# A change to a kernel

A Trainium2 kernel in raw Bass for eight cores. Each change is traced through the code before it is run; then its result is given, and at the end why.

## The inputs

From the reference program:

~~~python
kernel_name = 'mk_sandwich_d1_jaxref_1024_8476a2'
~~~

The reference program's inputs, by name, type and shape, before any split over the cores:

~~~text
L0_attn_x: float32 [2, 8192, 1024]
L0_attn_wq: float32 [1024, 1024]
L0_attn_wk: float32 [1024, 1024]
L0_attn_wv: float32 [1024, 1024]
L0_attn_wg: float32 [1024, 1024]
L0_attn_wo: float32 [1024, 1024]
L0_ffn_gate_w: float32 [16, 1024]
L0_ffn_gate_b: float32 [16]
L0_ffn_We1: float32 [16, 1024, 512]
L0_ffn_be1: float32 [16, 512]
L0_ffn_We2: float32 [16, 512, 1024]
L0_ffn_be2: float32 [16, 1024]
L0_ffn_We3: float32 [16, 1024, 512]
L0_ffn_be3: float32 [16, 512]
L0_ffn_ws1: float32 [1024, 1024]
L0_ffn_bs1: float32 [1024]
L0_ffn_ws2: float32 [1024, 1024]
L0_ffn_bs2: float32 [1024]
L0_ffn_ws3: float32 [1024, 1024]
L0_ffn_bs3: float32 [1024]
~~~

## The kernel

This version passes the check below. Parts that the changes do not touch are left out, as marked.

~~~python
import numpy as np
import ml_dtypes
from contextlib import ExitStack
import concourse.bass as bass
import concourse.mybir as mybir
from concourse.bass_utils import run_bass_kernel_spmd
F32 = mybir.dt.float32
BF16 = mybir.dt.bfloat16
U32 = mybir.dt.uint32
I32 = mybir.dt.int32
AF = mybir.ActivationFunctionType
ALU = mybir.AluOpType
AX = mybir.AxisListType
NCORE = 8
B, S, D = 2, 8192, 1024
H, DH = 16, 64
TCORE = S * B // NCORE
NT = TCORE // 128
PRE = 3 * TCORE
NPT = PRE // 128
E, INTER = 16, 512
EPS = 1e-5
ROPE_BASE = 10000.0
SBUF_BASE = 16512
SBUF_END = 229376
WNAMES = ("wq", "wk", "wv", "wg", "wo")
XR = 6
OWN_CASTS, SHARED_CASTS = (0, 2, 4, 6, 8, 10), (1, 5, 9)
YR = 6
BIG = 1.0e30
NRT = TCORE * 2 // 256 + E - 1
NCOL = 2 * NRT
WROW = 12 * D
class Arena:
    def __init__(self, nc, base=SBUF_BASE):
        self.nc = nc
        self.off = base
        self.hi = base
    def alloc(self, name, shape, dtype, align=64):
        per_part = int(np.prod(shape[1:])) * mybir.dt.size(dtype)
        self.off = (self.off + align - 1) // align * align
        t = self.nc.alloc_sbuf_tensor_at(name, list(shape), dtype, offset=self.off)
        self.off += per_part
        self.hi = max(self.hi, self.off)
        assert self.off <= SBUF_END, f"SBUF overflow at {name}: {self.off}"
        return t
def build_nc():
    nc = bass.Bass("TRN2", target_bir_lowering=False)
    def din(name, shape, dt=F32):
        return nc.dram_tensor(name, list(shape), dt, kind="ExternalInput").ap()
    x_own = din("x_own", [TCORE, D])
    x_pre = din("x_pre", [PRE, D])
    w_in = {n: din(n, [128, 8, D]) for n in WNAMES}
    gate_w = din("gate_w", [128, 8, E])
    gate_b = din("gate_b", [128, E])
    wexp = din("wexp", [E * 128, 12, D])
    bexp = din("bexp", [E * 128, 8])
    be2 = din("be2", [E + 1, D])
    wshr = din("wshr", [128, 24, D])
    bs1, bs3 = din("bs1", [128, 8]), din("bs3", [128, 8])
    ident_in = din("ident_in", [128, 128], BF16)
    cos_own = din("cos_own", [128, NT, DH])
    sin_own = din("sin_own", [128, NT, DH])
    cos_pre_h = din("cos_pre", [128, NPT, DH], BF16)
    sin_pre_h = din("sin_pre", [128, NPT, DH], BF16)
    cmask_h = din("cmask", [128, 128], BF16)
    vdec_own_h = din("vdec_own", [128, NT, H])
    dec_own_h = din("dec_own", [128, NT, H])
    tri_h, one_h = din("tri", [128, 128], BF16), din("ones", [128, 128], BF16)
    iota_h, pcol_h = din("iota", [128, 128], BF16), din("pcol", [128, 1])
    order_h = din("order", [128, 2 * NT])
    below_h = din("below", [128, E, E])
    tileno_h, steps_h = din("tileno", [128, NRT]), din("steps", [128, 8])
    rev16_h = din("rev16", [128, E])
    rev4_h = din("rev4", [128, 4])
    vdec_h = din("vdec", [128, NPT, H])
    out_t = nc.dram_tensor("out", [TCORE, D], F32, kind="ExternalOutput").ap()
    x2d = nc.dram_tensor("x2d", [TCORE, D], BF16, kind="Internal").ap()
    wxbf = nc.dram_tensor("wxbf", [E * 128, WROW], BF16, kind="Internal").ap()
    wsbf = nc.dram_tensor("wsbf", [128, 24, D], BF16, kind="Internal").ap()
    ysc = nc.dram_tensor("ysc", [2 * TCORE, D], F32, kind="Internal").ap()
    xscr = nc.dram_tensor("xscr", [TCORE, D], F32, kind="Internal").ap()
    A = Arena(nc)
    ident = A.alloc("ident", [128, 128], BF16)
    tri_sb = A.alloc("tri_sb", [128, 128], BF16)
    one_sb = A.alloc("one_sb", [128, 128], BF16)
    iota_sb = A.alloc("iota_sb", [128, 128], BF16)
    pcol = A.alloc("pcol", [128, 1], F32)
    order_sb = A.alloc("order_sb", [128, 2 * NT], F32)
    below_sb = A.alloc("below_sb", [128, E, E], F32)
    tileno = A.alloc("tileno", [128, NRT], F32)
    steps = A.alloc("steps", [128, 8], F32)
    widx = A.alloc("widx", [128, NRT], U32)
    tokx = A.alloc("tokx", [128, NCOL], U32)
    ydst = A.alloc("ydst", [128, NCOL], U32)
    wgt = A.alloc("wgt", [128, 2, NT], F32)
    combine_fm = A.alloc("combine_fm", [E + 1, TCORE], BF16)
    gb_bcast = A.alloc("gb_bcast", [128, E], F32)
    bs1T = A.alloc("bs1T", [128, 8], F32)
    bs3T = A.alloc("bs3T", [128, 8], F32)
    be2_sb = A.alloc("be2_sb", [E + 1, D], BF16)
    gateT = A.alloc("gateT", [128, 8, E], BF16)
    bw = A.alloc("bw", [128, 3, 8], F32)
    Xln2_fm = A.alloc("Xln2_fm", [128, 8, TCORE], BF16)
    pre_top = A.off
    A.off = nc.lookup_mloc(Xln2_fm).addr
    cos_pre_sb = A.alloc("cos_pre_sb", [128, NPT, DH], BF16)
    sin_pre_sb = A.alloc("sin_pre_sb", [128, NPT, DH], BF16)
    vdec_sb = A.alloc("vdec_sb", [128, NPT, H], F32)
    k_pre = A.alloc("k_pre", [128, 2, D], BF16)
    v_pre = A.alloc("v_pre", [128, 2, D], BF16)
    assert A.off <= pre_top
    A.off = pre_top
    rev16 = A.alloc("rev16", [128, E], F32)
    rev4 = A.alloc("rev4", [128, 4], F32)
    mhalf = A.alloc("mhalf", [128, 1], F32)
# ... lines 117 to 151 left out
    def at(tile):
        return nc.lookup_mloc(tile).addr
    A.off = route_base
    GT = {n: A.alloc(f"gt_{n}", [128, NT, E], F32) for n in ("p", "s", "a", "b", "c", "d")}
    GS = {n: A.alloc(f"gs_{n}", [128, NT, 4], F32) for n in ("m1", "m2", "gs", "k", "w")}
    GC = {n: A.alloc(f"gc_{n}", [128, NT, 1], F32) for n in ("r", "m", "f")}
# ... lines 158 to 160 left out
    before = A.alloc("before", [128, 1 + NT, E], BF16)
# ... lines 162 to 180 left out
    assert A.off <= SBUF_END, A.off
    ws1 = nc.alloc_sbuf_tensor_at("ws1", [128, 8, D], BF16, offset=at(wT["wq"]))
    ws3 = nc.alloc_sbuf_tensor_at("ws3", [128, 8, D], BF16, offset=at(wT["wk"]))
    ws2 = nc.alloc_sbuf_tensor_at("ws2", [128, 8, D], BF16, offset=at(wT["wv"]))
    hs = nc.alloc_sbuf_tensor_at("hs", [128, 8, TCORE], BF16, offset=at(wT["wg"]))
    A.off = ffn_base
    wring = [A.alloc("wring0", [128, WROW], BF16), A.alloc("wring1", [128, WROW], BF16),
             nc.alloc_sbuf_tensor_at("wring2", [128, WROW], BF16, offset=at(ws1))]
    Xg = A.alloc("Xg", [128, 3, 2, D], BF16)
    XgT = A.alloc("XgT", [128, 2, 8, 256], BF16)
# ... lines 191 to 200 left out
    assert A.off <= at(hr)
    su_s = h1s.ap().rearrange("p a n -> p (a n)").rearrange("p (a n) -> p a n", n=512)
    pT = nc.alloc_psum_tensor("pT", [128, 8, 128], BF16)
    pA = nc.alloc_psum_tensor("pA", [128, 512], F32)
    pB = nc.alloc_psum_tensor("pB", [128, 512], F32)
    pQT = nc.alloc_psum_tensor("pQT", [128, 8, 128], BF16)
    pKT = nc.alloc_psum_tensor("pKT", [128, 8, 128], BF16)
    pS0 = nc.alloc_psum_tensor("pS0", [128, 512], F32)
    pS1 = nc.alloc_psum_tensor("pS1", [128, 512], F32)
    pO = nc.alloc_psum_tensor("pO", [128, 512], F32)
    pQT_f = pQT.ap().rearrange("p c n -> p (c n)").bitcast(F32)
    pKT_f = pKT.ap().rearrange("p c n -> p (c n)").bitcast(F32)
    UB = (pA[:, :], pB[:, :], pS0[:, :], pS1[:, :])
    SUP = ((pS0[:, :], pS1[:, :]), (pA[:, :], pB[:, :]))
    YBANK = (pO[:, :], pKT_f)
    PA, PS = (pA, pB), (pS0, pS1)
    pR = pQT_f
    ROT = ((pA[:, :], pB[:, :]), (pS0[:, :], pS1[:, :]), (pO[:, :], pKT_f))
    def bank_pair(t, k):
        return ROT[(7 * t + k) % 3]
# ... lines 221 to 225 left out
    out_tt = out_t.rearrange("(t p) d -> p t d", p=128)
    NX = NPT + NT
    PT = (pT, pQT)
    PR = (pO[:, :], pKT_f)
    tuse = {}
    for t in range(NT + 1):
        for what, tt in (("m", t - 1), ("x", t - 2), ("q", t), ("k", t), ("T", t + 1)):
            if 0 <= tt < NT:
                tuse[what, tt] = len(tuse) + 1
    tuse["x", NT - 1] = len(tuse) + 1
    with ExitStack() as ctx:
        def sem(name):
            return ctx.enter_context(nc.semaphore(name))
        s_ident, s_const, s_pre = sem("ld_ident"), sem("ld_const"), sem("ld_pretables")
        s_w = {n: sem(f"w_{n}") for n in WNAMES}
        s_gw, s_castb = sem("w_gate"), sem("cast_be2")
        s_x = tuple(sem(f"ld_x{i}") for i in range(XR))
        s_spill = tuple(sem(f"spill{i}") for i in range(XR))
        s_set, s_dv, s_pl = sem("dve_setup"), sem("dve_chain"), sem("pool_chain")
        s_bn, s_var, s_nmr, s_xln = sem("bn_done"), sem("ln_var"), sem("ln_nmr"), sem("xln_ready")
        s_xT, s_xfm = sem("xln_tr"), sem("xlnfm_ready")
        s_k0, s_kev0, s_kev1 = sem("k_half0"), sem("k_half0_read"), sem("k_half1_read")
        s_v0, s_vev0 = sem("v_half0"), sem("v_half0_read")
        s_pk, s_pv, s_rope, s_vev = sem("k_done"), sem("v_done"), sem("rope_done"), sem("v_ready")
        s_ps, s_rev = sem("pre_state"), sem("R_evicted")
        s_oq, s_ok, s_ov, s_og = sem("own_q"), sem("own_k"), sem("own_v"), sem("own_g")
        s_oqr, s_okr, s_ove, s_oge = sem("own_q_read"), sem("own_k_read"), sem("own_v_ready"), sem("own_g_read")
        s_qtm, s_ktm, s_gbf = sem("q_rotated"), sem("k_rotated"), sem("g_scaled")
        s_tb, s_tbe = sem("tbank_written"), sem("tbank_evicted")
        s_sc, s_msk, s_o, s_m = sem("scores"), sem("masked_ready"), sem("o_done"), sem("m_ready")
        s_st, s_rbd = sem("state_mm"), sem("R_bd_ready")
        s_wo, s_ap, s_u = sem("wo_done"), sem("ln2_applied"), sem("u_ready")
        s_bn2, s_var2, s_nmr2 = sem("ln2_bn"), sem("ln2_var"), sem("ln2_nmr")
        s_bn3, s_var3, s_nmr3, s_x2 = sem("ln3_bn"), sem("ln3_var"), sem("ln3_nmr"), sem("x2_tm")
        s_gl, s_gmx, s_gexp, s_comb = sem("gate_logits"), sem("gate_max"), sem("gate_exp"), sem("comb_ready")
        s_ct, s_cev = sem("comb_tr"), sem("combine_ready")
        s_xc, s_sc_ws, s_x2d = sem("expert_cast"), sem("shared_cast"), sem("x2_stored")
        s_ws = tuple(sem(f"ws{i}") for i in (1, 3, 2))
        s_su1, s_su3, s_sus, s_suev = sem("su_h1"), sem("su_h3"), sem("su_silu"), sem("su_ready")
        s_cho, s_rank, s_inv = sem("chosen_ready"), sem("rank_mm"), sem("invert_mm")
        s_hot, s_wix, s_tok = sem("hot_ready"), sem("widx_ready"), sem("tok_ready")
        s_wg = tuple(sem(f"wgather{i}") for i in range(3))
        s_xg = tuple(sem(f"xgather{i}") for i in range(3))
        s_xgT, s_xga, s_xgd = sem("xg_tr"), sem("xgT_half0"), sem("xgT_half1")
        s_u1, s_u3, s_sil, s_h = sem("up1"), sem("up3"), sem("silu_done"), sem("h_ready")
        s_y, s_ye0, s_ye1 = sem("y_mm"), sem("y_half0"), sem("y_half1")
        s_ysc = tuple(sem(f"y_scatter{i}") for i in range(4))
        s_z, s_zr, s_acc, s_yl = sem("z_mm"), sem("z_read"), sem("acc_ready"), tuple(sem(f"ld_y{i}") for i in range(YR))
        s_ul = tuple(sem(f"ld_u{i}") for i in range(8))
        s_bn4, s_var4, s_nmr4, s_ap4 = sem("ln4_bn"), sem("ln4_var"), sem("ln4_nmr"), sem("ln4_applied")
        s_out, s_ost = sem("out_ready"), tuple(sem(f"st_out{i}") for i in range(3))
        block = ctx.enter_context(nc.Block())
        @block.sync
        def _(sp):
            for i in range(3):
                sp.dma_start(out=xtile[:, i, :], in_=x_pre_t[:, i, :]).then_inc(s_x[i], 16)
            sp.dma_start(out=ident[:, :], in_=ident_in[:, :]).then_inc(s_ident, 16)
            sp.dma_start(out=cos_pre_sb[:, :, :], in_=cos_pre_h[:, :, :]).then_inc(s_pre, 16)
            sp.dma_start(out=sin_pre_sb[:, :, :], in_=sin_pre_h[:, :, :]).then_inc(s_pre, 16)
            sp.dma_start(out=vdec_sb[:, :, :], in_=vdec_h[:, :, :]).then_inc(s_pre, 16)
            for i in range(3, XR):
                sp.dma_start(out=xtile[:, i, :], in_=x_pre_t[:, i, :]).then_inc(s_x[i], 16)
            sp.dma_start(out=cos_own_sb[:, :, :], in_=cos_own[:, :, :]).then_inc(s_const, 16)
            sp.dma_start(out=sin_own_sb[:, :, :], in_=sin_own[:, :, :]).then_inc(s_const, 16)
            sp.dma_start(out=cmask_sb[:, :], in_=cmask_h[:, :]).then_inc(s_const, 16)
            sp.dma_start(out=vdo_sb[:, :, :], in_=vdec_own_h[:, :, :]).then_inc(s_const, 16)
            sp.dma_start(out=dco_sb[:, :, :], in_=dec_own_h[:, :, :]).then_inc(s_const, 16)
            sp.dma_start(out=gb_bcast[:, :], in_=gate_b[:, :]).then_inc(s_const, 16)
            sp.dma_start(out=tri_sb[:, :], in_=tri_h[:, :]).then_inc(s_const, 16)
            sp.dma_start(out=one_sb[:, :], in_=one_h[:, :]).then_inc(s_const, 16)
            sp.dma_start(out=iota_sb[:, :], in_=iota_h[:, :]).then_inc(s_const, 16)
            sp.dma_start(out=pcol[:, :], in_=pcol_h[:, :]).then_inc(s_const, 16)
            sp.dma_start(out=order_sb[:, :], in_=order_h[:, :]).then_inc(s_const, 16)
            sp.dma_start(out=below_sb[:, :, :], in_=below_h[:, :, :]).then_inc(s_const, 16)
            sp.dma_start(out=tileno[:, :], in_=tileno_h[:, :]).then_inc(s_const, 16)
            sp.dma_start(out=steps[:, :], in_=steps_h[:, :]).then_inc(s_const, 16)
            sp.dma_start(out=bs1T[:, :], in_=bs1[:, :]).then_inc(s_const, 16)
            sp.dma_start(out=bs3T[:, :], in_=bs3[:, :]).then_inc(s_const, 16)
            sp.dma_start(out=rev16[:, :], in_=rev16_h[:, :]).then_inc(s_const, 16)
            sp.dma_start(out=rev4[:, :], in_=rev4_h[:, :]).then_inc(s_const, 16)
            for i in range(XR, NPT + XR):
                sp.wait_ge(s_xln, i - XR + 1)
                src = x_pre_t[:, i, :] if i < NPT else x_own_t[:, i - NPT, :]
                sp.dma_start(out=xtile[:, i % XR, :], in_=src).then_inc(s_x[i % XR], 16)
            for t in range(NT):
                b = (NPT + t) % XR
                if t == NT - 2:
                    sp.wait_ge(s_sc_ws, 48)
                    sp.wait_ge(s_oq, 2 * NT)
                    sp.dma_start(out=ws1[:, :, :], in_=wsbf[:, 0:8, :]).then_inc(s_ws[0], 16)
                    sp.wait_ge(s_ok, 2 * NT)
                    sp.dma_start(out=ws3[:, :, :], in_=wsbf[:, 8:16, :]).then_inc(s_ws[1], 16)
                    sp.wait_ge(s_ov, 2 * NT)
                    sp.dma_start(out=ws2[:, :, :], in_=wsbf[:, 16:24, :]).then_inc(s_ws[2], 16)
                sp.wait_ge(s_x2, t + 1)
                sp.dma_start(out=x2d_t[:, t, :], in_=x2_bf[:, :]).then_inc(s_x2d, 16)
                sp.dma_start(out=xscr_t[:, t, :], in_=xtile[:, b, :]).then_inc(s_spill[b], 16)
                if t + XR < NT:
                    sp.wait_ge(s_spill[b], 16 * (t // XR + 1))
                    sp.dma_start(out=xtile[:, b, :], in_=x_own_t[:, t + XR, :]).then_inc(s_x[b], 16)
            for t in range(NT - XR, NT):
                sp.wait_ge(s_spill[(NPT + t) % XR], 16 * (t // XR + 1))
            def u_load(t):
                if t >= 8:
                    sp.wait_ge(s_out, t - 7)
                sp.dma_start(out=uring[:, (t + 4) % 8, :], in_=xscr_t[:, t, :]).then_inc(s_ul[t % 8], 16)
            sp.wait_ge(s_su3, 32)
            for t in range(4):
                u_load(t)
            for r in range(4):
                sp.wait_ge(s_ysc[r], 16 * ((NCOL - r + 3) // 4))
            for t in range(NT):
                if t >= YR:
                    sp.wait_ge(s_acc, t - YR + 1)
                sp.dma_start(out=ya[:, t % YR, :], in_=ysc_t[:, 0, t, :]).then_inc(s_yl[t % YR], 16)
                sp.dma_start(out=yb[:, t % YR, :], in_=ysc_t[:, 1, t, :]).then_inc(s_yl[t % YR], 16)
                if 2 <= t and t + 2 < NT:
                    u_load(t + 2)
            for k in range(3):
                sp.wait_ge(s_ost[k], 16 * len(range(k, NT, 3)))
        @block.gpsimd
        def _(pool):
            chain = [0]
            def wload(n):
                for c in range(2):
                    pool.dma_start(out=wT[n][:, 4 * c:4 * c + 4, :], in_=w_in[n][:, 4 * c:4 * c + 4, :]).then_inc(s_w[n], 16)
            def rsqrt(slot, done):
                pool.tensor_scalar(ve[:, slot, :], mv[:, slot, 1:2], EPS, None, ALU.add).then_inc(s_pl, 1)
                pool.wait_ge(s_pl, chain[0] + 1)
                pool.tensor_tensor(rstd[:, slot, :], ve[:, slot, :], mhalf[:, :], ALU.pow).then_inc(s_pl, 1)
                pool.wait_ge(s_pl, chain[0] + 2)
                chain[0] += 2
                pool.tensor_scalar(nmr[:, slot, :], mv[:, slot, 0:1], rstd[:, slot, :], -1.0, ALU.mult,
                                   ALU.mult).then_inc(done, 1)
            def ln1(i):
                pool.wait_ge(s_var, i + 1)
                if i >= 4:
                    pool.wait_ge(s_xln, i - 3)
                rsqrt(i % 4, s_nmr)
            wx3 = wxbf.rearrange("r (c d) -> r c d", d=D)
            def expert_cast(e):
                pool.dma_start(out=wx3[e * 128:(e + 1) * 128, :, :], in_=wexp[e * 128:(e + 1) * 128, :, :]).then_inc(s_xc, 16)
            wload("wk")
            wload("wv")
            pool.wait_ge(s_set, 3)
            for i in range(3):
                ln1(i)
            for n in ("wq", "wg", "wo"):
                wload(n)
            pool.dma_start(out=gateT[:, :, :], in_=gate_w[:, :, :]).then_inc(s_gw, 16)
            pool.dma_start(out=be2_sb[:, :], in_=be2[:, :]).then_inc(s_castb, 16)
            for i in range(3, NPT + 2):
                ln1(i)
                if i % 4 == 1 and i < 45:
                    expert_cast((i - 5) // 4)
            pool.wait_ge(s_const, 16 * 18)
            for t in range(NT + 1):
                if t + 2 < NT:
                    ln1(NPT + t + 2)
                if t > 0:
                    pool.wait_ge(s_var2, t)
                    if t > 2:
                        pool.wait_ge(s_ap, 2 * (t - 2))
                    rsqrt(4 + (t - 1) % 2, s_nmr2)
                    pool.wait_ge(s_var3, t)
                    if t > 2:
                        pool.wait_ge(s_x2, t - 2)
                    rsqrt(6 + (t - 1) % 2, s_nmr3)
                if t in OWN_CASTS:
                    expert_cast(10 + OWN_CASTS.index(t))
                elif t in SHARED_CASTS:
                    c = 8 * SHARED_CASTS.index(t)
                    pool.dma_start(out=wsbf[:, c:c + 8, :], in_=wshr[:, c:c + 8, :]).then_inc(s_sc_ws, 16)
                if t < NT:
                    pool.wait_ge(s_oge, 2 * t + 2)
                    if t > 0:
                        pool.wait_ge(s_m, 2 * t)
                    pool.tensor_tensor(g_bf.ap().rearrange("p (h d) -> p h d", d=DH),
                                       g_f.ap().rearrange("p (h d) -> p h d", d=DH),
                                       dco_sb[:, t, :][:, :, None].broadcast_to([128, H, DH]), ALU.mult).then_inc(s_gbf, 1)
            off = bass.IndirectOffsetOnAxis
            last_row, last_y = pool.to_reg(E * 128 - 1), pool.to_reg(2 * TCORE - 1)
            def weights(j):
                pool.indirect_dma_start(out=wring[j % 3][:, :], out_offset=None, in_=wxbf[:, :],
                                        in_offset=off(ap=widx[:, j:j + 1], axis=0),
                                        bounds_check=last_row, oob_is_err=False).then_inc(s_wg[j % 3], 16)
                pool.indirect_dma_start(out=bw[:, j % 3, :], out_offset=None, in_=bexp[:, :],
                                        in_offset=off(ap=widx[:, j:j + 1], axis=0),
                                        bounds_check=last_row, oob_is_err=False).then_inc(s_wg[j % 3], 16)
            def tokens(j):
                for a in range(2):
                    pool.indirect_dma_start(out=Xg[:, j % 3, a, :], out_offset=None, in_=x2d[:, :],
                                            in_offset=off(ap=tokx[:, 2 * j + a:2 * j + a + 1], axis=0)).then_inc(s_xg[j % 3], 16)
            pool.wait_ge(s_xc, 16 * E)
            pool.wait_ge(s_x2d, 16 * NT)
            for t in range(NT - XR, NT):
                pool.wait_ge(s_spill[(NPT + t) % XR], 16 * (t // XR + 1))
            pool.wait_ge(s_tok, 1)
            for j in range(2):
                weights(j)
                tokens(j)
            pool.wait_ge(s_su3, 32)
            weights(2)
            tokens(2)
            for j in range(NRT):
                if j + 3 < NRT:
                    pool.wait_ge(s_y, 4 * (j + 1))
                    pool.wait_ge(s_h, 4 * (j + 1))
                    pool.wait_ge(s_wg[j % 3], 32 * (j // 3 + 1))
# ... lines 435 to 437 left out
                for a in range(2):
# ... lines 439 to 441 left out
                    if n >= 4:
                        pool.wait_ge(s_ysc[n % 4], 16 * (n // 4))
                    pool.indirect_dma_start(out=ysc[:, :], out_offset=off(ap=ydst[:, n:n + 1], axis=0),
                                            in_=Yb[:, n % 4, :], in_offset=None,
                                            bounds_check=last_y, oob_is_err=False).then_inc(s_ysc[n % 4], 16)
# ... lines 447 to 452 left out
        def _(pe):
            pe.wait_ge(s_ident, 16)
            def tr8(src, bank):
                for ch in range(8):
                    last = pe.transpose(bank[:, ch, :], src[:, ch * 128:(ch + 1) * 128], ident[:, :])
                return last
            def half(wname, xf, bank, hf):
                for ch in range(8):
                    last = pe.matmul(bank, xf[:, ch * 128:(ch + 1) * 128],
                                     wT[wname][:, ch, hf * 512:(hf + 1) * 512], start=(ch == 0), stop=(ch == 7))
                return last
            def pre_T(i):
                pe.wait_ge(s_xln, i + 1)
                if i >= 2:
                    pe.wait_ge(s_xfm, i - 1)
                tr8(xln_bf[:, i % 2, :], PT[i % 2]).then_inc(s_xT, 1)
            def pre_S(i):
                pe.wait_ge(s_rope, i + 1)
                pe.wait_ge(s_vev, i + 1)
                for j in range(8):
                    last = pe.matmul(PR[j // 4][:, (j % 4) * 128:(j % 4 + 1) * 128],
                                     k_pre[:, i % 2, j * 128:(j + 1) * 128], v_pre[:, i % 2, j * 128:(j + 1) * 128],
                                     start=(i == 0 and j % 4 == 0), stop=(i == NPT - 1), skip_group_check=True)
                last.then_inc(s_ps, 1)
            pre_T(0)
# ... lines 478 to 502 left out
            def to_tbank(what, t, src, bank=pT):
                n = tuse[what, t]
                if n > 1:
                    pe.wait_ge(s_tbe, n - 1)
                else:
                    pe.wait_ge(s_xfm, NPT + 1)
                tr8(src, bank).then_inc(s_tb, 1)
            def wo_half(t, xf, hf):
                half("wo", xf, bank_pair(t + 1, 2)[hf], hf).then_inc(s_wo, 1)
            def attend(t):
                sb, ob = bank_pair(t, 5), bank_pair(t, 6)
                def scores(jj):
                    for j in range(4 * jj, 4 * jj + 4):
                        for r in range(2):
                            last = pe.matmul(sb[r][:, (j % 4) * 128:(j % 4 + 1) * 128], kT[r * 64:(r + 1) * 64, j, :],
                                             qT[r * 64:(r + 1) * 64, j, :], start=(j % 4 == 0), stop=True,
                                             skip_group_check=True)
                            if j % 4 == 3:
                                last.then_inc(s_sc, 1)
                def values(g4):
                    pe.wait_ge(s_msk, 4 * t + g4 + 1)
                    for jj in range(4):
                        h = 8 * (g4 // 2) + 2 * jj + g4 % 2
                        last = pe.matmul(ob[g4 // 2][:, (h % 8) * DH:(h % 8 + 1) * DH], masked[:, g4, jj * 128:(jj + 1) * 128],
                                         v_tm[:, h * DH:(h + 1) * DH], start=False, stop=True, skip_group_check=True)
                    last.then_inc(s_o, 1)
# ... lines 529 to 540 left out
                if t + 1 < NT:
                    for h in range(H):
                        j, r = h // 2, h % 2
                        last = pe.matmul(pR[r * 64:(r + 1) * 64, j * DH:(j + 1) * DH], k_tm[:, h * DH:(h + 1) * DH],
                                         v_tm[:, h * DH:(h + 1) * DH], start=(t == 0 and j == 0), stop=(t == NT - 2),
                                         skip_group_check=True)
                    last.then_inc(s_st, 1)
                values(2)
                values(3)
            for t in range(NT):
                xf = xlnfm[:, t % 2, :]
                pe.wait_ge(s_xfm, NPT + 1) if t == 0 else pe.wait_ge(s_tbe, tuse["T", t])
                for hf in range(2):
                    if t > 0:
                        pe.wait_ge(s_oge, 2 * t - 1 + hf)
                    else:
                        pe.wait_ge(s_kev0 if hf == 0 else s_kev1, NPT)
                    half("wq", xf, bank_pair(t, 0)[hf], hf).then_inc(s_oq, 1)
                if t > 0:
                    pe.wait_ge(s_m, 2 * t)
                    to_tbank("m", t - 1, m_tm)
                for hf in range(2):
                    if t > 0:
                        pe.wait_ge(s_msk, 4 * t - 1 + hf)
                    else:
                        pe.wait_ge(s_vev0 if hf == 0 else s_vev, NPT)
                    half("wk", xf, bank_pair(t, 1)[hf], hf).then_inc(s_ok, 1)
                if t > 1:
                    pe.wait_ge(s_x2, t - 1)
                    to_tbank("x", t - 2, x2_bf)
                if t > 0:
                    pe.wait_ge(s_tbe, tuse["m", t - 1])
                    wo_half(t - 1, mT.ap().rearrange("p c n -> p (c n)"), 0)
                    wo_half(t - 1, mT.ap().rearrange("p c n -> p (c n)"), 1)
                pe.wait_ge(s_qtm, t + 1)
                to_tbank("q", t, q_tm)
                for hf in range(2):
                    pe.wait_ge(s_oqr, 2 * t + 1 + hf)
                    half("wv", xf, bank_pair(t, 3)[hf], hf).then_inc(s_ov, 1)
                pe.wait_ge(s_ktm, t + 1)
                to_tbank("k", t, k_tm)
                for hf in range(2):
                    pe.wait_ge(s_okr, 2 * t + 1 + hf)
                    half("wg", xf, bank_pair(t, 4)[hf], hf).then_inc(s_og, 1)
                if t + 1 < NT:
                    pe.wait_ge(s_xln, NPT + t + 2)
                    to_tbank("T", t + 1, xln_bf[:, (t + 1) % 2, :])
                if t == 0:
                    pe.wait_ge(s_rev, 4)
                attend(t)
            pe.wait_ge(s_m, 2 * NT)
            to_tbank("m", NT - 1, m_tm)
            pe.wait_ge(s_x2, NT - 1)
            to_tbank("x", NT - 2, x2_bf)
            pe.wait_ge(s_tbe, tuse["m", NT - 1])
            wo_half(NT - 1, mT.ap().rearrange("p c n -> p (c n)"), 0)
            wo_half(NT - 1, mT.ap().rearrange("p c n -> p (c n)"), 1)
            def logits(t):
                for ch in range(8):
                    last = pe.matmul(pKT_f[:, t * E:(t + 1) * E], Xln2_fm[:, ch, t * 128:(t + 1) * 128], gateT[:, ch, :],
                                     start=(ch == 0), stop=(ch == 7))
                return last
            def shared_up(c):
                blk, o = divmod(c, 8)
                if c >= 2:
                    pe.wait_ge(s_suev, c - 1)
                for w, bank, done in ((ws1, SUP[c % 2][0], s_su1), (ws3, SUP[c % 2][1], s_su3)):
                    for ch in range(8):
                        last = pe.matmul(bank, w[:, ch, o * 128:(o + 1) * 128], Xln2_fm[:, ch, blk * 512:(blk + 1) * 512],
                                         start=(ch == 0), stop=(ch == 7))
                    last.then_inc(done, 1)
            pe.wait_ge(s_ws[0], 16)
            pe.wait_ge(s_ws[1], 16)
            pe.wait_ge(s_tbe, tuse["x", NT - 2])
            shared_up(0)
            pe.wait_ge(s_ap, 2 * NT)
            shared_up(1)
            pe.wait_ge(s_gw, 16)
            for t in range(NT - 1):
                logits(t)
            pe.wait_ge(s_x2, NT)
            to_tbank("x", NT - 1, x2_bf)
            shared_up(2)
            pe.wait_ge(s_tbe, tuse["x", NT - 1])
            logits(NT - 1).then_inc(s_gl, 1)
            for c in range(3, 10):
                shared_up(c)
            pe.wait_ge(s_cho, 1)
            flat = "p t e -> p (t e)"
            pe.matmul(pO[:, 0:NT * E], tri_sb[:, :], chosen.ap().rearrange(flat), start=True, stop=False)
            pe.matmul(pO[:, 0:NT * E], one_sb[:, :], before[:, 0:NT, :].rearrange(flat), start=False, stop=True)
            pe.matmul(pO[:, NT * E:NT * E + E], one_sb[:, :], before[:, NT, :], start=True, stop=True).then_inc(s_rank, 1)
            pe.wait_ge(s_comb, 1)
            for k, bank in enumerate((pT, pQT)):
                for tt in range(8):
                    last = pe.transpose(bank[0:E + 1, tt, :], comb_t[:, 8 * k + tt, :], ident[:, :])
                last.then_inc(s_ct, 1)
            for c in range(10, 18):
                shared_up(c)
            pe.wait_ge(s_hot, 1)
            for q in range(2 * NT):
                last = pe.matmul(pKT_f[:, 0:2 * NCOL], rowhot[:, q, :], colval[:, q, :, :].rearrange("p v n -> p (v n)"),
                                 start=(q == 0), stop=(q == 2 * NT - 1))
            last.then_inc(s_inv, 1)
            for c in range(18, 32):
                shared_up(c)
            def tokens_T(j):
                pe.wait_ge(s_xg[j % 3], 32 * (j // 3 + 1))
                if j > 0:
                    pe.wait_ge(s_xga, j)
                    pe.wait_ge(s_xgd, j)
                for a, bank in enumerate((pT, pQT)):
                    tr8(Xg[:, j % 3, a, :], bank).then_inc(s_xgT, 1)
            pe.wait_ge(s_cev, 2)
            tokens_T(0)
            for j in range(NRT):
                w = wring[j % 3]
                pe.wait_ge(s_wg[j % 3], 32 * (j // 3 + 1))
                pe.wait_ge(s_xga, j + 1)
                pe.wait_ge(s_xgd, j + 1)
                for p2 in range(2):
                    if j > 0:
                        pe.wait_ge(s_h, 4 * j - 2 + 2 * p2)
                    else:
                        pe.wait_ge(s_suev, 32)
                    for v, done in ((0, s_u1), (1, s_u3)):
                        for ii in range(2):
                            for ch in range(8):
                                c0 = v * 4 * D + ch * INTER + (2 * p2 + ii) * 128
                                last = pe.matmul(UB[2 * p2 + v][:, ii * 256:(ii + 1) * 256], w[:, c0:c0 + 128],
                                                 XgT[:, j % 2, ch, :], start=(ch == 0), stop=(ch == 7))
                        last.then_inc(done, 1)
                if j + 1 < NRT:
                    tokens_T(j + 1)
                pe.wait_ge(s_h, 4 * (j + 1))
                for a in range(2):
                    for dh in range(2):
                        if 2 * j + a > 0:
                            pe.wait_ge(s_ye0 if dh == 0 else s_ye1, 2 * j + a)
                        else:
                            pe.wait_ge(s_tok, 1)
                        for ich in range(4):
                            c0 = 8 * D + ich * D + dh * 512
                            last = pe.matmul(YBANK[dh], hr[:, j % 2, ich, a * 128:(a + 1) * 128], w[:, c0:c0 + 512],
                                             start=(ich == 0), stop=(ich == 3))
                        last.then_inc(s_y, 1)
            pe.wait_ge(s_ws[2], 16)
            pe.wait_ge(s_castb, 16)
            for t in range(NT):
                for hf in range(2):
                    n = 2 * t + hf
                    if n >= 4:
                        pe.wait_ge(s_zr, n - 3)
                    bank = UB[n % 4]
                    for ch in range(8):
                        pe.matmul(bank, hs[:, ch, t * 128:(t + 1) * 128], ws2[:, ch, hf * 512:(hf + 1) * 512],
                                  start=(ch == 0), stop=False)
                    pe.matmul(bank, combine_fm[:, t * 128:(t + 1) * 128], be2_sb[:, hf * 512:(hf + 1) * 512],
                              start=False, stop=True).then_inc(s_z, 1)
        @block.scalar
        def _(act):
            act.wait_ge(s_set, 3)
            def ln1(i):
                act.wait_ge(s_nmr, i + 1)
                if i >= 2:
                    act.wait_ge(s_xT, i - 1) if i <= NPT + 2 else act.wait_ge(s_tb, tuse["T", i - 2 - NPT])
                act.activation(xln_bf[:, i % 2, :], xtile[:, i % XR, :], AF.Identity,
                               bias=nmr[:, i % 4, :], scale=rstd[:, i % 4, :]).then_inc(s_xln, 1)
            def pre_xfm(i):
                act.wait_ge(s_xT, i + 1)
                if i >= 2:
                    act.wait_ge(s_pv, i - 1)
                act.activation(xlnfm[:, i % 2, :].rearrange("p (c n) -> p c n", n=128), PT[i % 2][:, :, :],
                               AF.Identity).then_inc(s_xfm, 1)
            ln1(0)
            ln1(1)
            pre_xfm(0)
            for i in range(NPT):
                pre_xfm(i + 1)
                ln1(i + 2)
            def shared_silu(c):
                act.wait_ge(s_su1, c + 1)
                if c >= 2:
                    act.wait_ge(s_suev, c - 1)
                act.activation(su_s[:, c % 2, :], SUP[c % 2][0], AF.Silu, bias=bs1T[:, c % 8:c % 8 + 1]).then_inc(s_sus, 1)
            def from_tbank(what, t, dst):
                act.wait_ge(s_tb, tuse[what, t])
                act.activation(dst, pT[:, :, :], AF.Identity).then_inc(s_tbe, 1)
            for t in range(NT + 1):
                if t > 0:
                    if t > 1:
                        act.wait_ge(s_wo, 2 * (t - 1))
                    from_tbank("m", t - 1, mT[:, :, :])
                if 0 < t and t + 1 < NT:
                    ln1(NPT + t + 1)
                if t > 1:
# ... lines 737 to 760 left out
                if t > 0:
                    act.wait_ge(s_nmr3, t)
                    if t > 1:
                        act.wait_ge(s_tb, tuse["x", t - 2])
                        act.wait_ge(s_x2d, 16 * (t - 1))
                    act.activation(x2_bf[:, :], xtile[:, (NPT + t - 1) % XR, :], AF.Identity,
                                   bias=nmr[:, 6 + (t - 1) % 2, :], scale=rstd[:, 6 + (t - 1) % 2, :]).then_inc(s_x2, 1)
# ... lines 768 to 773 left out
            def tokens_T(j):
                act.wait_ge(s_xgT, 2 * j + 1)
                if j >= 2:
                    act.wait_ge(s_u3, 2 * (j - 1))
                act.activation(XgT[:, j % 2, :, 0:128], pT[:, :, :], AF.Identity).then_inc(s_xga, 1)
# ... lines 779 to 806 left out
        def _(dve):
            chain = [0]
            def link(inst):
                inst.then_inc(s_dv, 1)
                chain[0] += 1
            def settle():
                dve.wait_ge(s_dv, chain[0])
# ... lines 814 to 817 left out
            def moments(halves, slot, count, s_bnx, s_varx):
                dve.bn_stats(bnb[:, slot, 0:6], halves[0])
                dve.bn_stats(bnb[:, slot, 6:12], halves[1]).then_inc(s_bnx, 1)
                dve.wait_ge(s_bnx, count)
                dve.bn_aggr(mv[:, slot, :], bnb[:, slot, :]).then_inc(s_varx, 1)
            def ln1(i):
                dve.wait_ge(s_x[i % XR], 16 * (i // XR + 1))
                if i >= 4:
                    dve.wait_ge(s_nmr, i - 3)
                moments((xtile[:, i % XR, 0:512], xtile[:, i % XR, 512:1024]), i % 4, i + 1, s_bn, s_var)
            rA = ropeA.ap().rearrange("p (h s d) -> p h s d", s=2, d=32)
            rB = ropeB.ap().rearrange("p (h s d) -> p h s d", s=2, d=32)
            def turn(k, bank, cos_sb, sin_sb, i):
                c8 = cos_sb[:, i, :].rearrange("p (s d) -> p s d", s=2)[:, None, :, :].broadcast_to([128, 8, 2, 32])
                s8 = sin_sb[:, i, :].rearrange("p (s d) -> p s d", s=2)[:, None, :, :].broadcast_to([128, 8, 2, 32])
                pv = bank.rearrange("p (h s d) -> p h s d", s=2, d=32)
                dve.tensor_tensor(rA[:, 8 * k:8 * k + 8, :, :], pv, c8, ALU.mult)
                return dve.tensor_tensor(rB[:, 8 * k:8 * k + 8, :, :], pv[:, :, ::-1, :], s8, ALU.mult)
            def scaled_v(k, dst, bank, dec):
                return dve.tensor_tensor(dst[:, k * 512:(k + 1) * 512].rearrange("p (h d) -> p h d", d=DH),
                                         bank.rearrange("p (h d) -> p h d", d=DH),
                                         dec[:, 8 * k:8 * k + 8][:, :, None].broadcast_to([128, 8, DH]), ALU.mult)
            def pre_rope(i):
                for k, (done, freed) in enumerate(((s_k0, s_kev0), (s_pk, s_kev1))):
                    dve.wait_ge(done, i + 1)
                    if k == 0 and i > 0:
                        dve.wait_ge(s_rope, i)
                    turn(k, PA[k][:, :], cos_pre_sb, sin_pre_sb, i).then_inc(freed, 1)
                dve.wait_ge(s_kev1, i + 1)
                dve.tensor_add(k_pre[:, i % 2, :], ropeA[:, :], ropeB[:, :]).then_inc(s_rope, 1)
            def pre_v(i):
                for k, (done, freed) in enumerate(((s_v0, s_vev0), (s_pv, s_vev))):
                    dve.wait_ge(done, i + 1)
                    scaled_v(k, v_pre[:, i % 2, :], PS[k][:, :], vdec_sb[:, i, :]).then_inc(freed, 1)
# ... lines 852 to 870 left out
            def own_rope(t, pair, done, freed, dst, ready, before):
                for k in range(2):
                    dve.wait_ge(done, 2 * t + 1 + k)
                    if k == 0 and before is not None:
                        dve.wait_ge(before[0], before[1])
                    turn(k, pair[k], cos_own_sb, sin_own_sb, t).then_inc(freed, 1)
                dve.wait_ge(freed, 2 * t + 2)
                dve.tensor_add(dst[:, :], ropeA[:, :], ropeB[:, :]).then_inc(ready, 1)
            cm4 = cmask_sb[:, :][:, None, :].broadcast_to([128, 4, 128])
            for t in range(NT + 1):
                if t < NT:
                    if t > 0:
                        dve.wait_ge(s_tb, tuse["q", t - 1])
                    own_rope(t, bank_pair(t, 0), s_oq, s_oqr, q_tm, s_qtm, (s_ktm, t) if t > 0 else (s_rope, NPT))
                    if t + 2 < NT:
                        ln1(NPT + t + 2)
                    if t > 0:
                        dve.wait_ge(s_st, t)
                        dve.wait_ge(s_tb, tuse["k", t - 1])
                    own_rope(t, bank_pair(t, 1), s_ok, s_okr, k_tm, s_ktm, (s_qtm, t + 1))
                if t > 0:
                    wo = bank_pair(t, 2)
# ... lines 893 to 896 left out
                if t < NT:
                    if t > 0:
                        dve.wait_ge(s_o, 4 * t)
                    for k in range(2):
                        dve.wait_ge(s_ov, 2 * t + 1 + k)
                        scaled_v(k, v_tm[:, :], bank_pair(t, 3)[k], vdo_sb[:, t, :]).then_inc(s_ove, 1)
                if t > 0:
# ... lines 904 to 913 left out
                def mask(g4):
                    dve.wait_ge(s_sc, 4 * t + g4 + 1)
                    dve.tensor_tensor(masked[:, g4, :].rearrange("p (h n) -> p h n", n=128),
                                      sb[g4 % 2].rearrange("p (h n) -> p h n", n=128), cm4, ALU.mult).then_inc(s_msk, 1)
# ... lines 918 to 926 left out
                for k in range(2):
                    dve.wait_ge(s_o, 4 * t + 2 * k + 2)
                    if k == 0 and t > 0:
                        dve.wait_ge(s_tb, tuse["m", t - 1])
                    dve.tensor_tensor(m_tm[:, k * 512:(k + 1) * 512], ob[k], g_bf[:, k * 512:(k + 1) * 512],
                                      ALU.mult).then_inc(s_m, 1)
            def shared_h(c):
                blk, o = divmod(c, 8)
                dve.wait_ge(s_sus, c + 1)
                dve.wait_ge(s_su3, c + 1)
                dve.scalar_tensor_tensor(hs[:, o, blk * 512:(blk + 1) * 512], SUP[c % 2][1], bs3T[:, o:o + 1],
                                         su_s[:, c % 2, :], ALU.add, ALU.mult).then_inc(s_suev, 1)
# ... lines 939 to 941 left out
            def v4(tile):
                return tile.ap().rearrange("p t (g e) -> p t g e", g=4)
            def col(tile, n):
                return tile[:, :, :].broadcast_to([128, NT, n])
            def col4(tile):
                return tile.ap()[:, :, :, None].broadcast_to([128, NT, 4, 4])
            def step(inst):
                link(inst)
                settle()
            def first_max(src, n, rev, eq, one):
                step(dve.tensor_reduce(TM[:, :, 0], src, AX.X, ALU.max))
                step(dve.tensor_tensor(eq, src, col(TM, n), ALU.is_equal))
                step(dve.tensor_tensor(eq, eq, rev, ALU.mult))
                step(dve.tensor_reduce(TF[:, :, 0], eq, AX.X, ALU.max))
                step(dve.tensor_tensor(one, col(TF, n), rev, ALU.is_equal))
# ... lines 957 to 1032 left out
            step(dve.tensor_scalar(col_i[:, :, :], slot_i[:, :, :], 7, None, ALU.arith_shift_right))
            dve.tensor_copy(row_f[:, :], row_i.ap().rearrange("p k t -> p (k t)"))
            step(dve.tensor_copy(col_f[:, :], col_i.ap().rearrange("p k t -> p (k t)")))
            dve.tensor_tensor(colhot[:, :, :], iota_sb[:, 0:NCOL][:, None, :].broadcast_to([128, 2 * NT, NCOL]),
                              col_f[:, :, None].broadcast_to([128, 2 * NT, NCOL]), ALU.is_equal)
# ... lines 1038 to 1065 left out
            def tokens_T(j):
                dve.wait_ge(s_xgT, 2 * j + 2)
                if j >= 2:
                    dve.wait_ge(s_u3, 2 * (j - 1))
                dve.tensor_copy(XgT[:, j % 2, :, 128:256], pQT[:, :, :]).then_inc(s_xgd, 1)
            tokens_T(0)
            for j in range(NRT):
                for ich in range(4):
                    n = 4 * j + ich
                    dve.wait_ge(s_sil, n + 1)
                    dve.wait_ge(s_u3, 2 * j + ich // 2 + 1)
                    if ich == 0 and j >= 2:
                        dve.wait_ge(s_y, 4 * (j - 1))
                    dve.scalar_tensor_tensor(hr[:, j % 2, ich, :], UB[2 * (ich // 2) + 1][:, (ich % 2) * 256:(ich % 2 + 1) * 256], bw[:, j % 3, 4 + ich:5 + ich],
# ... lines 1080 to 1111 left out
def _tables(core):
# ... lines 1113 to 1116 left out
    def rope_tabs(positions):
        th = positions[:, :, None] * inv[None, None, :]
        cos = np.cos(th)
        cos = np.concatenate([cos, cos], axis=2)
        sin = np.sin(th)
        sin_signed = np.concatenate([-sin, sin], axis=2)
        return cos.astype(np.float32), sin_signed.astype(np.float32)
# ... lines 1124 to 1137 left out
    order = np.arange(2 * NT, dtype=np.float32) - 64.0
    below = (np.arange(E)[None, :] < np.arange(E)[:, None]).astype(np.float32)
    def rows(a, dt=np.float32):
        return np.ascontiguousarray(np.broadcast_to(np.asarray(a, dtype=dt)[None], (128,) + np.shape(a)))
    return dict(cos_own=cos_o, sin_own=sin_o, cos_pre=cos_p, sin_pre=sin_p,
# ... lines 1143 to 1146 left out
                rev16=np.tile(np.arange(E, 0, -1, dtype=np.float32), (128, 1)),
                rev4=np.tile(np.arange(4, 0, -1, dtype=np.float32), (128, 1)), vdec=np.ascontiguousarray(vdec),
                ident_in=np.eye(128, dtype=ml_dtypes.bfloat16))
def _by_input(w):
    w = np.asarray(w)
    return np.ascontiguousarray(w.T.reshape(8, 128, w.shape[0]).transpose(1, 0, 2))
def _rows8(w):
    return np.asarray(w).reshape(8, 128, D).transpose(1, 0, 2)
def _bias_rows(b):
    return np.asarray(b).reshape(E, 4, 128).transpose(0, 2, 1).reshape(E * 128, 4)
def _expert_rows(w1, w3, w2):
    def by_row(w, n):
        return np.asarray(w).reshape(E, n, 128, -1).transpose(0, 2, 1, 3).reshape(E * 128, 4 * D)
    return np.ascontiguousarray(np.concatenate([by_row(w1, 8), by_row(w3, 8), by_row(w2, 4)], axis=1)).reshape(E * 128, 12, D)
_NC_CACHE = {}
def kernel(L0_attn_x, L0_attn_wq, L0_attn_wk, L0_attn_wv, L0_attn_wg, L0_attn_wo,
# ... lines 1163 to 1165 left out
    X = np.ascontiguousarray(np.asarray(L0_attn_x, dtype=np.float32))
    shared = dict(
# ... lines 1168 to 1172 left out
        be2=np.ascontiguousarray(np.concatenate([np.asarray(L0_ffn_be2), np.asarray(L0_ffn_bs2).reshape(1, D)])),
        wshr=np.ascontiguousarray(np.concatenate([_rows8(L0_ffn_ws1), _rows8(L0_ffn_ws3), _rows8(L0_ffn_ws2)], axis=1)),
        bs1=np.ascontiguousarray(np.asarray(L0_ffn_bs1).reshape(8, 128).T),
        bs3=np.ascontiguousarray(np.asarray(L0_ffn_bs3).reshape(8, 128).T),
# ... lines 1177 to 1199 left out
~~~

## The check

Each version is built for the chip and then run in the instruction-level simulator with its race detector on. The run must end, and the outputs must be finite and agree with the reference within bounds. A version can fail by a data race, a semaphore race, a deadlock, NaN or inf, wrong values, a read of memory that it has not written, or a refusal by the build. The simulator fills memory that was never written with NaN and refuses most reads of bytes that still belong to an earlier tile.

## Change 1, to the kernel above

~~~diff
--- before.py
+++ after.py
@@ -25,7 +25,6 @@
 SBUF_END = 229376
 WNAMES = ("wq", "wk", "wv", "wg", "wo")
 XR = 6
-OWN_CASTS, SHARED_CASTS = (0, 2, 4, 6, 8, 10), (1, 5, 9)
 YR = 6
 BIG = 1.0e30
 NRT = TCORE * 2 // 256 + E - 1
@@ -77,7 +76,6 @@
     out_t = nc.dram_tensor("out", [TCORE, D], F32, kind="ExternalOutput").ap()
     x2d = nc.dram_tensor("x2d", [TCORE, D], BF16, kind="Internal").ap()
     wxbf = nc.dram_tensor("wxbf", [E * 128, WROW], BF16, kind="Internal").ap()
-    wsbf = nc.dram_tensor("wsbf", [128, 24, D], BF16, kind="Internal").ap()
     ysc = nc.dram_tensor("ysc", [2 * TCORE, D], F32, kind="Internal").ap()
     xscr = nc.dram_tensor("xscr", [TCORE, D], F32, kind="Internal").ap()
     A = Arena(nc)
@@ -259,8 +257,8 @@
         s_bn3, s_var3, s_nmr3, s_x2 = sem("ln3_bn"), sem("ln3_var"), sem("ln3_nmr"), sem("x2_tm")
         s_gl, s_gmx, s_gexp, s_comb = sem("gate_logits"), sem("gate_max"), sem("gate_exp"), sem("comb_ready")
         s_ct, s_cev = sem("comb_tr"), sem("combine_ready")
-        s_xc, s_sc_ws, s_x2d = sem("expert_cast"), sem("shared_cast"), sem("x2_stored")
-        s_ws = tuple(sem(f"ws{i}") for i in (1, 3, 2))
+        s_xc, s_x2d = sem("expert_cast"), sem("x2_stored")
+        s_ws13, s_ws2 = tuple(sem(f"ws13_{i}") for i in range(4)), sem("ws2")
         s_su1, s_su3, s_sus, s_suev = sem("su_h1"), sem("su_h3"), sem("su_silu"), sem("su_ready")
         s_cho, s_rank, s_inv = sem("chosen_ready"), sem("rank_mm"), sem("invert_mm")
         s_hot, s_wix, s_tok = sem("hot_ready"), sem("widx_ready"), sem("tok_ready")
@@ -309,14 +307,6 @@
                 sp.dma_start(out=xtile[:, i % XR, :], in_=src).then_inc(s_x[i % XR], 16)
             for t in range(NT):
                 b = (NPT + t) % XR
-                if t == NT - 2:
-                    sp.wait_ge(s_sc_ws, 48)
-                    sp.wait_ge(s_oq, 2 * NT)
-                    sp.dma_start(out=ws1[:, :, :], in_=wsbf[:, 0:8, :]).then_inc(s_ws[0], 16)
-                    sp.wait_ge(s_ok, 2 * NT)
-                    sp.dma_start(out=ws3[:, :, :], in_=wsbf[:, 8:16, :]).then_inc(s_ws[1], 16)
-                    sp.wait_ge(s_ov, 2 * NT)
-                    sp.dma_start(out=ws2[:, :, :], in_=wsbf[:, 16:24, :]).then_inc(s_ws[2], 16)
                 sp.wait_ge(s_x2, t + 1)
                 sp.dma_start(out=x2d_t[:, t, :], in_=x2_bf[:, :]).then_inc(s_x2d, 16)
                 sp.dma_start(out=xscr_t[:, t, :], in_=xtile[:, b, :]).then_inc(s_spill[b], 16)
@@ -376,8 +366,8 @@
             pool.dma_start(out=be2_sb[:, :], in_=be2[:, :]).then_inc(s_castb, 16)
             for i in range(3, NPT + 2):
                 ln1(i)
-                if i % 4 == 1 and i < 45:
-                    expert_cast((i - 5) // 4)
+                if i % 5 == 3 and 3 < i < 45:
+                    expert_cast((i - 8) // 5)
             pool.wait_ge(s_const, 16 * 18)
             for t in range(NT + 1):
                 if t + 2 < NT:
@@ -391,11 +381,18 @@
                     if t > 2:
                         pool.wait_ge(s_x2, t - 2)
                     rsqrt(6 + (t - 1) % 2, s_nmr3)
-                if t in OWN_CASTS:
-                    expert_cast(10 + OWN_CASTS.index(t))
-                elif t in SHARED_CASTS:
-                    c = 8 * SHARED_CASTS.index(t)
-                    pool.dma_start(out=wsbf[:, c:c + 8, :], in_=wshr[:, c:c + 8, :]).then_inc(s_sc_ws, 16)
+                if t < NT and t % 2 == 0:
+                    expert_cast(8 + t // 2)
+                if t == NT - 1:
+                    pool.wait_ge(s_oq, 2 * NT)
+                    pool.wait_ge(s_ok, 2 * NT)
+                    for c in range(4):
+                        cs = slice(c * 256, (c + 1) * 256)
+                        pool.dma_start(out=ws1[:, :, cs], in_=wshr[:, 0:8, cs]).then_inc(s_ws13[c], 16)
+                        pool.dma_start(out=ws3[:, :, cs], in_=wshr[:, 8:16, cs]).then_inc(s_ws13[c], 16)
+                if t == NT:
+                    pool.wait_ge(s_ov, 2 * NT)
+                    pool.dma_start(out=ws2[:, :, :], in_=wshr[:, 16:24, :]).then_inc(s_ws2, 16)
                 if t < NT:
                     pool.wait_ge(s_oge, 2 * t + 2)
                     if t > 0:
@@ -602,6 +599,8 @@
                 return last
             def shared_up(c):
                 blk, o = divmod(c, 8)
+                if c < 8 and c % 2 == 0:
+                    pe.wait_ge(s_ws13[c // 2], 32)
                 if c >= 2:
                     pe.wait_ge(s_suev, c - 1)
                 for w, bank, done in ((ws1, SUP[c % 2][0], s_su1), (ws3, SUP[c % 2][1], s_su3)):
@@ -609,8 +608,6 @@
                         last = pe.matmul(bank, w[:, ch, o * 128:(o + 1) * 128], Xln2_fm[:, ch, blk * 512:(blk + 1) * 512],
                                          start=(ch == 0), stop=(ch == 7))
                     last.then_inc(done, 1)
-            pe.wait_ge(s_ws[0], 16)
-            pe.wait_ge(s_ws[1], 16)
             pe.wait_ge(s_tbe, tuse["x", NT - 2])
             shared_up(0)
             pe.wait_ge(s_ap, 2 * NT)
@@ -684,7 +681,7 @@
                             last = pe.matmul(YBANK[dh], hr[:, j % 2, ich, a * 128:(a + 1) * 128], w[:, c0:c0 + 512],
                                              start=(ich == 0), stop=(ich == 3))
                         last.then_inc(s_y, 1)
-            pe.wait_ge(s_ws[2], 16)
+            pe.wait_ge(s_ws2, 16)
             pe.wait_ge(s_castb, 16)
             for t in range(NT):
                 for hf in range(2):
~~~

### Trace

1. The diff, in order.
- `OWN_CASTS, SHARED_CASTS` and the DRAM tensor `wsbf` go.
- `s_sc_ws` and the three `s_ws` go; four `s_ws13` and one `s_ws2` come.
- On SP, the block at `t == NT - 2` goes: waits on `s_sc_ws`, `s_oq`, `s_ok`, `s_ov`, and three loads into `ws1`, `ws3`, `ws2`.
- On GpSimd, the expert casts in the prefix loop move to `i % 5 == 3`.
- In the own loop, expert casts run on even `t`; at `t == NT - 1` eight cast loads go into `ws1`/`ws3`; at `t == NT` one goes into `ws2`.
- On PE, `shared_up` waits on `s_ws13[c // 2]`, the two `s_ws` waits go, and the final wait becomes `s_ws2`.

2. Constants: TCORE = 8192*2/8 = 2048, NT = 16, NPT = 48. The prefix loop runs i from 3 to 49. `i % 5 == 3 and 3 < i < 45` takes 8, 13, 18, 23, 28, 33, 38, 43, and `(i - 8) // 5` gives 0 to 7. The own loop, `t < NT and t % 2 == 0`, takes 0, 2, ..., 14, giving 8 to 15. All 16 experts are cast once, so `s_xc` ends at 256, which `pool.wait_ge(s_xc, 16 * E)` needs. No row block of `wxbf` is missed.

3. Does the new load overwrite `wq`, `wk` or `wv` while PE still reads them? `ws1` lies at `wT["wq"]`, `ws3` at `wT["wk"]`, `ws2` at `wT["wv"]`, each 8*1024*2 = 16384 bytes per partition. `half("wq", ...).then_inc(s_oq, 1)` runs twice per tile, so 32 comes with the second half of tile 15. The Trainium skill's TensorE page says matmuls complete in program order, and the increment sits on the matmul itself, so at 32 every read of `wq` is finished. The same holds for `s_ok` (the prefix projections by `wk` precede on PE) and `s_ov`. GpSimd waits on all of these before issuing the corresponding DMAs. The waits that left SP are thus carried by the new issuer, and no read is overtaken.

4. Can those waits close a cycle? GpSimd at t = 15 stands at `s_oq >= 32` and `s_ok >= 32` before producing `g_bf` for tile 15. PE in iteration 15 issues q(15), needing `s_oge` 29 and 30 (tile 14) and the "T" bank of tile 15, whose `ln1(63)` GpSimd issued at t = 13. Next comes `pe.wait_ge(s_m, 30)`, tile 14, whose `g_bf` was made in GpSimd's iteration 14. Then k(15) needs `s_msk` 59 and 60, tile 14 again. None needs the tile 15 product. Moreover, GpSimd has already passed `s_var2 >= 15`; those moments follow `wo_half(14, ...)`, which PE issues after k(15). By then both counts are at 32. The DVE lines between `wo` and the moments are partly left out, but the semaphore names and the PE order suffice.

5. At t = 16, `s_var2 >= 16` rests on `wo_half(15, ...)` after the loop on PE, later than v(15). `s_ov >= 32` is already met. There is no cycle there, nor does `g_bf` apply, since `t < NT` is false.

6. Do the PE waits cover every column read? `shared_up(0)` reads columns 0:128 of both matrices and waits `s_ws13[0] >= 32`; chunk 0 is columns 0:256, loaded by one DMA for `ws1` and one for `ws3`, 16 each. c = 1 reads 128:256, covered by the same wait. c = 2 waits on chunk 1 (256:512); c = 6 on chunk 3 (768:1024); c = 7 reads 896:1024. For c = 8 to 31, `o` repeats 0 to 7 with all four chunks already awaited. 32 is the full total of each semaphore, so the Trainium skill's warning about two DMAs sharing a semaphore does not bite: no partial mixture reaches 32.

7. Could PE stall in `shared_up(0)` while GpSimd needs PE? The chunk loads are issued at GpSimd t = 15, ahead of anything that needs work after `wo_half(15, ...)`. What stands after them on GpSimd at t = 15 is `s_oge >= 32` and `s_m >= 30`, both fed by earlier PE work. At t = 16 the waits need `s_wo` for tile 15, issued before `shared_up(0)`. The chain moves forward.

8. Operands: the source is fp32, the destination bf16. The Trainium skill ties a casting DMA to the GpSimd queue, and these are on it. Destination `ws1[:, :, cs]` and source `wshr[:, 0:8, cs]` are both [128, 8, 256] with contiguous 512- and 1024-byte runs; partitions stay in dim 0. About 1024 runs per DMA leave each engine far below any limit named. `ws2` takes `wshr[:, 16:24, :]`, the chunk that `_rows8(L0_ffn_ws2)` fills, and 0:8 and 8:16 are ws1 and ws3, in the host's order.

9. Later users of the same bytes: `wring2` starts at `at(ws1)`, 24576 bytes, thus over `ws1` and beyond. `weights(2)` follows `s_su3 >= 32`, after PE has awaited all four chunks and read them. `hs` lies at `wg`, not written by the new DMAs. `ws2` is read after `pe.wait_ge(s_ws2, 16)`, its only increment.

10. SP without its block: the stores of `x2_bf` and the spills keep `s_x2`; `u_load` keeps `s_su3 >= 32`. Nothing left on SP reads the removed `wsbf`. No removed name shows in the printed lines. Semaphores rise by one from about 138.

11. Weighing: no fault was found in counting, ordering or legality. The riskiest new access is the write of `ws3` over `wk` from GpSimd, closed by `pool.wait_ge(s_ok, 2 * NT)`, with its reader closed by `pe.wait_ge(s_ws13[c // 2], 32)`. The forecast is that the version passes.

Verdict before the run: it passes the check (chance of passing: 92 in 100).

### Result

The version passed the check. It also gave the right result on a Trainium2 chip.

## Why change 1 passed

A near version failed with a data race:

~~~text
RaceCondition: Single-core race (core 0)
WRITE(wxbf) without proper synchronization with prior op WRITE(wxbf) that updates expert_cast to 144, but this WRITE only waited on expert_cast >= 0. Both are SDMA packets (numbered per (queue, engine) ring, over the whole run, in the order their producers registered them): prior is packets on SWDGE queue 0 (qPoolDynamic) engines 0,1,2,3,4,5,6,7,8,9,10,11,12,13,14,15 (#20 on engine 0); current is packets on SWDGE queue 0 (qPoolDynamic) engines 0,1,2,3,4,5,6,7,8,9,10,11,12,13,14,15 (#21 on engine 0): same ring (engine 0), but no packet from #20 up to (not including) #21 carries DMB or WB, and a [cut]
[cut]
~~~

From that version to this one:

~~~diff
--- before.py
+++ after.py
@@ -367,5 +367,5 @@
             for i in range(3, NPT + 2):
                 ln1(i)
-                if i % 5 == 3 and i > 3:
+                if i % 5 == 3 and 3 < i < 45:
                     expert_cast((i - 8) // 5)
             pool.wait_ge(s_const, 16 * 18)
~~~

The moved expert casts could most easily have broken. In this version `if i % 5 == 3 and 3 < i < 45:` fires at i = 8, 13, ..., 43 and casts experts 0 to 7. The own loop's `expert_cast(8 + t // 2)` casts 8 to 15 at even t. Each row block of `wxbf` has one writer, so the casts need no order among themselves. `pool.wait_ge(s_xc, 16 * E)` then waits for all 256 counts before any gather.

In the near version `i > 3` admits one more trip. The loop ends at i = 49, so i = 48 casts expert (48 - 8) // 5 = 8, the ninth cast, which brings `expert_cast` to 9 * 16 = 144. At t = 0 the own loop casts expert 8 again, with no wait on `s_xc` in between. The message names just this: a prior write of `wxbf` reaching 144 and a current write that waited on `expert_cast >= 0`, both on the GpSimd queue. The rule comes from the message and from the Trainium skill's DMA page: one queue does not order a DMA's write after an earlier DMA's write, and a completion wait does.

The direct loads over `wq`, `wk` and `wv` hold by `pool.wait_ge(s_oq, 2 * NT)` and its `s_ok` and `s_ov` twins, with `pe.wait_ge(s_ws13[c // 2], 32)` guarding the reads of `ws1` and `ws3` and `pe.wait_ge(s_ws2, 16)` those of `ws2`.

The trace in hindsight. The forecast was right. Step 2 decided it: it listed the trips, 8 to 43, and concluded "All 16 experts are cast once", which recounts correctly. It did not spell out that i = 48 is what `< 45` shuts out. Step 4 rested partly on left-out DVE lines between `wo` and the moments; the passing run settles that no deadlock follows there. Step 10 spoke only for printed lines about removed names; the build settles that too. Its count of about 138 semaphores recounts to 138 before and 139 after.

To carry over. When DMA writes of numbered blocks are re-spread over two loops, list the index of every trip in both, the last included, and check that each block is written once; a shared queue does not order a second write.
